# A change to a kernel

A Trainium2 kernel in raw Bass. Each change is traced through the code before it is run; then its result is given, and at the end why.

## The inputs

From the reference program:

~~~python
kernel_name = 'mk_lm_tower_d2_tok_ids256_r4_019969'
~~~

The reference program's inputs, by name, type and shape:

~~~text
x: int32 [64, 256]
L0_tok_emb_2: float32 [125000, 64]
L0_tok_emb_3: float32 [125000, 64]
L0_tok_emb_4: float32 [125000, 64]
L0_attn_kw1: float32 [64, 64]
L0_attn_kb1: float32 [64]
L0_attn_kw2: float32 [32, 64]
L0_attn_kb2: float32 [32]
L0_attn_qw1: float32 [64, 64]
L0_attn_qb1: float32 [64]
L0_attn_qw2: float32 [32, 64]
L0_attn_qb2: float32 [32]
L0_attn_vw: float32 [64, 64]
L0_attn_vb: float32 [64]
L0_ffn_W_gat: float32 [64, 16]
L0_ffn_att_src: float32 [4, 4]
L0_ffn_att_dst: float32 [4, 4]
L0_ffn_b_gat: float32 [16]
L0_ffn_ln_gamma: float32 [16]
L0_ffn_ln_beta: float32 [16]
L0_ffn_W1: float32 [4, 64, 128]
L0_ffn_b1: float32 [4, 128]
L0_ffn_W2: float32 [4, 128, 64]
L0_ffn_b2: float32 [4, 64]
L0_ffn_edge_index: int32 [2, 262144]
L1_attn_W_qkv: float32 [192, 64]
L1_attn_b_qkv: float32 [192]
L1_attn_kln_w: float32 [16, 1, 4]
L1_attn_kln_b: float32 [16, 1, 4]
L1_attn_vln_w: float32 [16, 1, 4]
L1_attn_vln_b: float32 [16, 1, 4]
L1_attn_W_proj: float32 [64, 64]
L1_attn_b_proj: float32 [64]
L1_ffn_attention_mask: float32 [8, 1, 1, 1024]
L1_ffn_wr: float32 [64, 1]
L1_ffn_br: float32 [1]
L1_ffn_w1: float32 [64, 256]
L1_ffn_b1: float32 [256]
L1_ffn_w2: float32 [256, 64]
L1_ffn_b2: float32 [64]
~~~

## The kernel

This version passes the check below. Parts that the changes do not touch are left out, as marked.

~~~python
from contextlib import ExitStack
import concourse.bass as bass
from concourse import mybir
ALU = mybir.AluOpType
ACT = mybir.ActivationFunctionType
AX = mybir.AxisListType
F32 = mybir.dt.float32
BF16 = mybir.dt.bfloat16
I32 = mybir.dt.int32
U32 = mybir.dt.uint32
P = 128
B, T, D = 64, 256, 64
M = B * T
TILES = M // P
# ... lines 15 to 17 left out
ST = 4
SB = ST // 2
SLOTS = TILES // ST
TURNS = SLOTS // 2
SN = ST * P
# ... lines 23 to 29 left out
EXPERTS, HEADS = 4, 4
HID = 2 * D
KEY_BASE = 1 << 29
ROW = 24
# ... lines 34 to 36 left out
KEEP = T // 2 - 1
# ... lines 38 to 43 left out
CONST, CONST_N = columns([
    ("ident", 128), ("causal", 384), ("fold", 1), ("sin_scale", 1),
    ("sin_bias", 1), ("eps", 1), ("iota", 128), ("bit_sign", 7), ("before", 128), ("embed", 512),
# ... lines 47 to 49 left out
WEIGHT, WEIGHT_N = columns([
    ("k_w1", 128), ("q_w1", 128), ("k_w2", 128), ("q_w2", 128), ("v_w", 128), ("k_b1", 1), ("q_b1", 1), ("k_b2", 1), ("q_b2", 1), ("v_b", 64),
# ... lines 52 to 57 left out
class Chain:
    def __init__(self, eng, sem):
        self.eng, self.sem, self.base, self.n = eng, sem, 0, 0
    def step(self, ins):
        ins.then_inc(self.sem, 1)
        self.n += 1
    def settle(self):
        self.eng.wait_ge(self.sem, self.base + self.n)
# ... lines 66 to 70 left out
    def end(self, turns):
        assert self.n == self.per_turn, (self.n, self.per_turn)
        self.base, self.n = 0, self.start + turns * self.per_turn
def pause(eng, sem, value, spent):
    eng.wait_ge(sem, value)
    eng.sem_inc(spent, 1)
# ... lines 77 to 87 left out
def exact_rows(do, v, to, row, part, rest, kept, C):
    for n in range(3):
        do(v.tensor_copy(to, row if n == 0 else rest))
        do(v.tensor_copy(part, to))
        do(v.tensor_tensor(rest, row if n == 0 else rest, part, ALU.subtract))
        if n == 0:
            do(v.tensor_scalar(kept, part, C("ident")[:, 0:1], None, ALU.mult))
        else:
            do(v.scalar_tensor_tensor(out=kept, in0=part, scalar=C("ident")[:, n:n + 1], in1=kept, op0=ALU.mult, op1=ALU.add))
# ... lines 97 to 111 left out
def ln_root(nc, mem, act, s_sums, s_root):
    act.wait_ge(s_sums, 1)
    nc.scalar.activation(mem["rstd"][:], mem["rstd"][:], ACT.Sqrt, scale=1.0 / D, bias=mem["C"]("eps")).then_inc(s_root, 1)
def ln_finish(nc, mem, dve, s_sums, s_root):
    dve.sem_inc(s_sums, 1)
    dve.wait_ge(s_root, 1)
    nc.vector.reciprocal(mem["rstd"][:], mem["rstd"][:])
def staggered(eng, step, stages, chain=None, per_turn=0):
    def edge(n):
        step([n - s if 0 <= n - s < SLOTS else None for s in range(stages)], n % 2)
    first = stages + (stages % 2)
    for n in range(first):
        edge(n)
    turns = (SLOTS - first) // 2
    with eng.Fori(0, turns) as i:
        if chain is not None:
            chain.turn(i, per_turn)
        for r in range(2):
            step([i * 2 + (first + r - s) for s in range(stages)], r)
        if chain is not None:
            chain.end(turns)
    for n in range(SLOTS, SLOTS + stages - 1):
# ... lines 134 to 141 left out
BLOCKS = 8
SIDES = TILES // BLOCKS
ROWS_T = CHUNKS * PC
ET = 2
EN = ET * P
ESLOTS = TILES // ET
pool_cols = lambda t: t.rearrange("p (n c) -> p n c", c=CH)[:, :, 0:GC]
# ... lines 149 to 156 stand in the diff
    with ExitStack() as ctx:
        sb = lambda name, shape, dt=F32: ctx.enter_context(nc.sbuf_tensor("fr_" + name, shape, dt))
        ps = lambda name, shape: ctx.enter_context(nc.psum_tensor("fr_" + name, shape, F32))
        sems = []
        def sem(name):
            sems.append(ctx.enter_context(nc.semaphore("fr_" + name)))
            return sems[-1]
        low = hash_space[0:B]
        triple = lambda ap: ap.rearrange("b (n t) -> b n t", n=3)
        hashes, quot, quotf = triple(low[:, 0:3 * T]), triple(low[:, 3 * T:6 * T].bitcast(I32)), triple(low[:, 6 * T:9 * T])
        idf, idi = low[:, 9 * T:10 * T + 3], low[:, 10 * T + 4:11 * T + 4].bitcast(I32)
        rows = sb("rows", [P, TILES, 3], I32)
        ring = sb("ring", [P, RINGS, 3, ST, D])
        ends = late[:, 0:2 * COLS].rearrange("p (two c) -> p two c", two=2)
# ... lines 171 to 175 left out
        x0, x1 = sb("x0", [P, 2, SB, D]), sb("x1", [P, ST, D])
        xt = sb("xt", [P, T])
        hid, u, phi = sb("hid", [P, 2, T]), sb("u", [P, 2, T]), sb("phi", [P, 2, T])
        val, sm = sb("val", [P, 2, SB, D]), sb("sm", [P, SB, 384])
        junk, spare = sb("junk", [P, 2, ST, D]), sb("spare", [P, 1])
        away, var, std = (sb(n, [P, 2, TILES]) for n in ("away", "var", "std"))
        wx, wide = sb("wx", [P, 2, ROW]), sb("wide", [P, 2, 16])
        tab = sb("tab", [P, TILES, ROW])
        rest = sb("rest", [P, BLOCKS, 4, 16])
# ... lines 185 to 199 stand in the diff
            sem(n) for n in ("emb", "ev", "std0", "std1", "x0", "x1", "xtp", "xt", "x1p", "x1t", "wx"))
        s_hid_p, s_hid, s_v, s_val, s_ph, s_u, s_fold, s_phi, s_sc, s_sm, s_out, s_res, s_tab_p, s_tab = (
            sem(n) for n in ("hidp", "hid", "v", "val", "ph", "u", "fold", "phi", "sc", "sm", "out", "res", "tabp", "tab"))
        ident = C("ident")
        kept = {"k": keys, "t": tops}
        slot = lambda s: slice(s * ST, s * ST + ST)
# ... lines 206 to 212 stand in the diff
        @block.sync
        def _(sp):
            sp.dma_start(idi, ids).then_inc(s_ids, 16)
            sp.dma_start(c[:], consts).then_inc(s_const, 16)
            sp.dma_start(ends, edges.rearrange("two (p c) -> p two c", p=P)).then_inc(s_edges, 16)
            sp.dma_start(w[:], weights).then_inc(s_weights, 16)
            def store(s):
                sp.wait_ge(s_tab, s + 1)
                sp.dma_start(table_dram.rearrange("(t p) r -> p t r", p=P)[:, slot(s)], tab[:, slot(s)]).then_inc(s_tab_w, 16)
# ... lines 222 to 233 left out
            for s in range(24, SLOTS):
                store(s)
            sp.wait_ge(s_tab_w, 16 * SLOTS)
            sp.wait_ge(s_keys, 16)
        @block.gpsimd
        def _(pool):
            nc.gpsimd.iota(nodes, pattern=[[-1, COLS]], base=EDGES - 1, channel_multiplier=-COLS).then_inc(s_iota, 1)
            pool.wait_ge(s_rows, 1)
            for s in range(SLOTS):
# ... lines 243 to 245 left out
                for n in range(3):
                    for t in range(ST):
                        pool.indirect_dma_start(
                            out=ring[:, r, n, t, :], out_offset=None, in_=tables[n],
                            in_offset=bass.IndirectOffsetOnAxis(ap=rows[:, s * ST + t, n:n + 1].bitcast(U32), axis=0),
                        ).then_inc(s_landed[r], 16)
        @block.scalar
        def _(act):
# ... lines 254 to 256 left out
            def one_set():
                ch.step(a.activation(spare[:], C("zero"), ACT.Silu)); ch.settle()
            def evict(s):
                act.wait_ge(s_emb, s + 1)
                for t in range(ST):
                    at = (t % 2) * P + (t // 2) * D
                    ins = a.activation(h[:, s * ST + t], p_emb[:, at:at + D], ACT.Copy, accum_out=away[:, 0, s * ST + t:s * ST + t + 1])
                    if t == ST - 1:
                        ins.then_inc(s_ev, 1)
                act.wait_ge(s_ev, s + 1)
            def squares(s, ln):
                ch.step(a.activation(away[:, ln, slot(s)], away[:, ln, slot(s)], ACT.Copy, scale=-1.0 / D)); ch.settle()
                for t in range(ST):
                    col = slice(s * ST + t, s * ST + t + 1)
                    ch.step(a.activation(junk[:, ln, t], h[:, s * ST + t], ACT.Square, bias=away[:, ln, col], accum_out=var[:, ln, col]))
                ch.settle()
            def root(s, ln):
# ... lines 274 to 288 stand in the diff
                if is_slot(s):
                    act.wait_ge(s_xt_p, s + 1)
                    a.activation(xt[:], p_xt, ACT.Copy).then_inc(s_xt, 1)
# ... lines 292 to 299 stand in the diff
                        ins = a.activation(h[:, before * ST + t], out_p[:, t], ACT.Copy, accum_out=away[:, 1, before * ST + t:before * ST + t + 1])
# ... lines 301 to 321 stand in the diff
            v = nc.vector
            ch.step(v.memset(idf[:, 0:3], 0.0))
            dve.wait_ge(s_ids, 16)
            ch.step(v.tensor_copy(idf[:, 3:], idi))
            ch.settle()
            for n in range(3):
                power = float(PRIME ** (n + 1) % VOCAB)
                earlier = idf[:, 3:] if n == 0 else hashes[:, n - 1, :]
                ch.step(v.scalar_tensor_tensor(out=hashes[:, n, :], in0=idf[:, 2 - n:2 - n + T], scalar=power, in1=earlier, op0=ALU.mult, op1=ALU.add))
# ... lines 331 to 339 left out
            v.tensor_copy(rows[:].rearrange("p (b two) n -> p n two b", two=2),
                          idx_t.rearrange("p (n two) b -> p n two b", two=2)).then_inc(s_rows, 1)
# ... lines 342 to 352 left out
            turns = [0]
            done = [0]
            at = [0]
            def score_weights():
                dve.wait_ge(s_weights, 16)
                gat = W("w_gat").rearrange("p (two f) -> p two f", two=2)
                ch.step(v.tensor_copy(wx[:, :, 0:16], gat))
                for n, name in enumerate(("att_src", "att_dst")):
                    ch.step(v.tensor_tensor(wide[:], gat, repeat(W(name), 2), ALU.mult)); ch.settle()
                    ch.step(v.tensor_reduce(wx[:, :, 16 + 4 * n:20 + 4 * n], wide[:].rearrange("p two (h e) -> p two h e", e=EXPERTS), AX.X, ALU.add)); ch.settle()
                dve.sem_inc(s_wx, 1)
            def normed(s, ln):
                dve.wait_ge((s_std0, s_std1)[ln], s + 1)
                ch.step(v.reciprocal(std[:, ln, slot(s)], std[:, ln, slot(s)])); ch.settle()
                for t in range(ST):
                    col = slice(s * ST + t, s * ST + t + 1)
                    to = x1[:, t] if ln else x0[:, t % 2, t // 2]
                    ins = v.tensor_scalar(to, h[:, s * ST + t], away[:, ln, col], std[:, ln, col], ALU.add, ALU.mult)
                ins.then_inc((s_x0, s_x1)[ln], 1)
            def split(j):
                tiles = slice(j * 32, j * 32 + 32)
                block_rows = tab[:, tiles, 0:16].rearrange("p (h k) f -> p k h f", k=BLOCKS)
                part = lambda n: parts[:, n, :, j * 64:j * 64 + 64].rearrange("p k (h f) -> p k h f", f=16)
                dve.wait_ge(s_tab, j * 8 + 8)
                ch.step(v.tensor_copy(part(0), block_rows)); ch.settle()
                ch.step(v.tensor_tensor(rest[:], block_rows, part(0), ALU.subtract)); ch.settle()
                ch.step(v.tensor_copy(part(1), rest[:])); ch.settle()
# ... lines 380 to 406 stand in the diff
            def exchange(arr, step, lo_from=None):
                pairs = lambda t: t.rearrange("p (n two d) -> p n two d", two=2, d=step)
                a = pairs(kept[arr][now[0]])
                left, right = a[:, :, 0, :], a[:, :, 1, :]
                o = pairs(kept[arr][1 - now[0]])
                if lo_from is not None:
                    left = pairs(lo_from)[:, :, 0, :]
                    ch.step(v.tensor_copy(right, pairs(lo_from)[:, :, 1, :]))
                    ch.settle()
# ... lines 416 to 421 stand in the diff
                    between(done[0])
            def turn(arr):
                turns[0] += 1
                dve.sem_inc(s_turn_go, 1)
                if arr == "k":
                    between(done[0] + 0.8)
                dve.wait_ge(s_turned, turns[0])
                return turned[:, 0:COLS if arr == "k" else P]
# ... lines 430 to 452 left out
            for k in range(1, 19):
# ... lines 454 to 456 left out
                elif k <= 10:
# ... lines 458 to 460 left out
                elif k == 11:
                    negate(cur[:, 0:COLS // 2], C("bit_sign")[:, 0:1])
                    negate(cur[:, COLS // 2:], C("flip")[:, 0:1])
                elif k < 18:
# ... lines 465 to 478 left out
            dve.sem_inc(s_sorted, 1)
# ... lines 480 to 483 left out
            dve.sem_inc(s_sorted, 1)
            src, side, keep, starts, drop, hi, lo = (mem[n] for n in ("src", "side", "keep", "starts", "drop", "hi", "lo"))
            few = tmp[:, 0:ROWS_T].rearrange("p (n c) -> p n c", c=PC)
            def prepare(part):
                if part == 0:
# ... lines 489 to 495 left out
                if part == 1:
# ... lines 497 to 499 left out
                if part == 2:
                    ch.step(v.tensor_scalar(tmp, key, 14, 1, ALU.logical_shift_right, ALU.bitwise_and)); ch.settle()
                    ch.step(v.tensor_copy(keep, tmp)); ch.settle()
                    ch.step(v.tensor_scalar(starts, keep, -1.0, 1.0, ALU.mult, ALU.add)); ch.settle()
                    ch.step(v.tensor_scalar(drop, starts, -BIG, None, ALU.mult))
                    ch.step(v.tensor_reduce(mem["has_start"][:], starts, AX.X, ALU.max))
                    ch.step(v.tensor_copy(mem["first_keep"][:], keep[:, 0:1]))
                    ch.step(v.memset(mem["zeros"][:], 0.0))
            ready = 0
            while at[0] < STEPS * 3:
# ... lines 510 to 516 stand in the diff
                prepare(ready)
                ready += 1
            split(3)
            ch.settle()
        @block.tensor
        def _(pe):
            pe.wait_ge(s_const, 16)
            pe.wait_ge(s_hash, 1)
            for n in range(3):
                for half in range(2):
# ... lines 527 to 535 stand in the diff
            def turn_at(stages):
                done, nth = 0, 0
                for n, (arr, top) in enumerate(PHASES[:-1]):
                    extra = 1 if n == 18 else 0
                    if top > 11:
                        for first in (0, top - 7):
                            if nth == turns[0] and done + first <= stages:
                                turn(arr, (done + first + extra) % 2)
                            nth += 1
                    done += top
                for n in range(2):
                    if nth + n == turns[0] and stages > STAGES_OF_SORT:
                        turn("t", n)
            def embed(s):
# ... lines 550 to 558 stand in the diff
                        mm = pe.matmul(p_emb[:, half * P:half * P + P], scale,
                                       ring[:, r, n].rearrange("p (b two) d -> p two b d", two=2)[:, half], start=(n == 0), stop=(n == 2))
                mm.then_inc(s_emb, 1)
# ... lines 562 to 586 stand in the diff
                        k, q = (phi[b * D:b * D + D, kq] for kq in range(2))
# ... lines 588 to 625 stand in the diff
    with ExitStack() as ctx:
        sb = lambda name, shape, dt: ctx.enter_context(nc.sbuf_tensor(name, shape, dt))
        sem = lambda name: ctx.enter_context(nc.semaphore("es_" + name))
        ps = lambda name, shape: ctx.enter_context(nc.psum_tensor(name, shape, F32))
        C, W, xts, parts = mem["C"], mem["W"], mem["xts"], mem["parts"]
        src, side, keep, starts, drop, hi, lo, within = (mem[n] for n in ("src", "side", "keep", "starts", "drop", "hi", "lo", "within"))
        away = sb("es_away", [P, 2, PC * P], F32)
        hot = sb("es_hot", [P, 2, 2, OH, P], BF16)
        pick = sb("es_pick", [P, 2, 2, BLOCKS, 4 * P], BF16)
        turned = pick[:, 0, 1].rearrange("p k n -> p (k n)").bitcast(F32)[:, 0:5 * P]
# ... lines 636 to 638 left out
        row0 = sb("es_row0", [P, ROW], F32)
        got = sb("es_got", [P, 2, CH, ROW], F32)
# ... lines 641 to 646 left out
        st = sb("es_st", [P, 2, CH + 1, ROW], F32)
        hid, y = sb("ex_hid", [P, 2, EN], F32), sb("ex_y", [P, ET, EXPERTS * D], F32)
        counts, iota = ps("es_counts", [P, 512])[:, 0:P], ps("es_iota", [P, 512])[:, 0:P]
        p_hid, p_y = ps("ex_phid", [P, 2, EN]), ps("ex_py", [P, ET, EXPERTS * D])
        p_got = ps("es_pgot", [P, PAIRS, 512])
        s_hid_p, s_hid, s_y_p, s_y, s_y_out = (sem(n) for n in ("hidp", "hid", "yp", "y", "yout"))
        s_dve, s_act, s_first, s_row0, s_diff, s_ex, s_state, s_spent, s_hot, s_used = (
            sem(n) for n in ("dve", "act", "first", "row0", "diff", "ex", "state", "spent", "hot", "used"))
        s_turned_p, s_turned, s_rows, s_pick, s_got_p, s_taken = (
            sem(n) for n in ("turnedp", "turned", "rows", "pick", "gotp", "taken"))
        s_landed, s_free, s_stored, s_away = ([sem(n + "0"), sem(n + "1")] for n in ("landed", "free", "stored", "away"))
# ... lines 658 to 660 left out
        def _(sp):
            states = state_dram.rearrange("(p c) r -> p c r", p=P)
            for r in range(2):
                sp.sem_inc(s_stored[r], 16)
            sp.sem_inc(s_y_out, 16)
            def load(n, r):
                sp.dma_start(away[:, r], rows[bass.ds(n, 1), :].broadcast_to([P, PC * P])).then_inc(s_away[r], 16)
            sp.wait_ge(s_turned, 2)
            by_block = sorted_keys[0:4 * P * P].rearrange("(b c p) -> c b p", b=4, p=P)
            sp.dma_start(by_block, turned[:, 0:4 * P].rearrange("c (b p) -> c b p", p=P)).then_inc(s_rows, 16)
            sp.dma_start(sorted_keys[4 * P * P:ROWS_T * P].rearrange("(c p) -> c p", p=P), turned[0:ROWS_T - 4 * P, 4 * P:5 * P]).then_inc(s_rows, 16)
# ... lines 672 to 705 left out
        def _(act):
# ... lines 707 to 710 left out
            a.activation(turned[:, 0:4 * P], p_turned[:, 0:4 * P], ACT.Copy).then_inc(s_turned, 1)
            a.activation(turned[0:last, 4 * P:5 * P], p_turned[0:last, 4 * P:5 * P], ACT.Copy).then_inc(s_turned, 1)
            def squares(r, half):
                for k in range(BLOCKS):
                    a.activation(pick[:, r, half, k], away[:, r, half * 4 * P:half * 4 * P + 4 * P], ACT.Square, bias=C("away")[:, k:k + 1]).then_inc(s_act, 1)
            def ones(nth, r, half):
                pause(act, s_act, nth * BLOCKS, s_spent)
                a.activation(pick[:, r, half], pick[:, r, half], ACT.Relu, scale=-1.0, bias=C("ones")).then_inc(s_pick, 1)
            act.wait_ge(s_rows, 32)
            for n in range(2):
                act.wait_ge(s_away[n], 16)
                for half in range(2):
                    squares(n, half)
                    ones(n * 2 + half + 1, n, half)
            def turn(i, with_experts, picks=2):
                for r in range(2):
                    c = i * 2 + r
                    if r < picks:
                        pause(act, s_away[r], i * 16 + 32, s_spent)
                        pause(act, s_got_p, c * PAIRS + 2, s_spent)
                        squares(r, 0)
                    if with_experts:
                        pause(act, s_hid_p, c * EXPERTS + 2, s_spent)
                        for n in range(2):
                            a.activation(hid[:, n], p_hid[:, n], ACT.Gelu, bias=W("e_b1")[:, n:n + 1]).then_inc(s_hid, 1)
# ... lines 736 to 739 left out
                    if with_experts:
                        pause(act, s_hid_p, c * EXPERTS + 4, s_spent)
                        for n in range(2):
                            pause(act, s_y_p, c * EXPERTS + n + 1, s_spent)
                            a.activation(hid[:, n], p_hid[:, n], ACT.Gelu, bias=W("e_b1")[:, n + 2:n + 3]).then_inc(s_hid, 1)
                    if r < picks:
                        pause(act, s_got_p, c * PAIRS + 4, s_spent)
                        squares(r, 1)
# ... lines 748 to 758 left out
        def _(pe):
            pe.wait_ge(s_first, 1)
            pe.matmul(counts, hot[:, 0, 0, 0, :], hot[:, 0, 1, 0, :], start=True, stop=False, skip_group_check=True).then_inc(s_used, 2)
            for b in range(5):
                n = min(P, ROWS_T - b * P)
                mm = pe.transpose(p_got[:].rearrange("p q n -> p (q n)")[0:n, b * P:b * P + P], within[:, b * P:b * P + n], C("ident"))
            mm.then_inc(s_turned_p, 1)
            def pair(n, r, q, first=False):
# ... lines 767 to 770 left out
                for c in range(2):
                    at = (q % 2) * 2 + c
                    for k in range(BLOCKS):
                        for part in range(3):
# ... lines 775 to 777 left out
            def expert(c, n):
# ... lines 779 to 781 left out
                mm.then_inc(s_hid_p, 1)
# ... lines 783 to 792 left out
            pe.wait_ge(s_turned, 2)
            pe.sem_inc(s_y, 1)
# ... lines 795 to 829 left out
            pe.matmul(counts, hot[:, 0, 0, 0, :], mem["zeros"][:], start=False, stop=True, skip_group_check=True).then_inc(s_used, 1)
        @block.vector
        def _(dve):
# ... lines 833 to 837 left out
            dve.sem_inc(s_first, 1)
# ... lines 839 to 845 left out
            def take(n, r, q):
                pause(dve, s_got_p, n * PAIRS + q + 1, s_spent)
                ch.step(v.tensor_tensor(prod[:], p_got[:, q].rearrange("p (c h f) -> p c h f", c=2, f=16), spread(own[:, 2 * q:2 * q + 2, :], 16), ALU.mult)); ch.settle()
                dve.sem_inc(s_taken, 1)
# ... lines 850 to 866 left out
            def turn(i, takes=2):
                for r in range(2):
# ... lines 869 to 900 left out
                    dve.sem_inc(s_free[r], 1)
# ... lines 902 to 904 left out
                    dve.sem_inc(s_state, 1)
# ... lines 906 to 922 left out
            ch.step(v.tensor_copy(mem["last"][:], st[:, 1, CH, :]))
# ... lines 924 to 926 left out
def join_runs(nc, mem, state_dram, end_dram):
    C = mem["C"]
    with ExitStack() as ctx:
        sb = lambda name, shape, dt: ctx.enter_context(nc.sbuf_tensor("jr_" + name, shape, dt))
        ps = lambda name, shape: ctx.enter_context(nc.psum_tensor("jr_" + name, shape, F32))
        sem = lambda name: ctx.enter_context(nc.semaphore("jr_" + name))
# ... lines 933 to 945 left out
        s_dve, s_total, s_pre, s_end, s_end_t, s_endd, s_pos, s_posok, s_row, s_wide, s_tr, s_ex, s_exd, s_car, s_back, s_ex2, s_ex2d, s_new, s_scat = (
            sem(n) for n in ("dve", "total", "pre", "end", "endt", "endd", "pos", "posok", "row", "wide", "tr", "ex", "exd", "car", "back", "ex2", "ex2d", "new", "scat"))
        block = ctx.enter_context(nc.Block())
        @block.vector
        def _(dve):
# ... lines 951 to 967 left out
            dve.sem_inc(s_wide, 1)
# ... lines 969 to 984 left out
            dve.sem_inc(s_car, 1)
# ... lines 986 to 1000 left out
            dve.sem_inc(s_ex2, 1)
# ... lines 1002 to 1008 left out
            dve.sem_inc(s_new, 1)
        @block.tensor
        def _(pe):
            pe.wait_ge(s_total, 1)
            pe.matmul(p_pre[:], C("before"), total[:], start=True, stop=True).then_inc(s_pre, 1)
            pe.wait_ge(s_end, 1)
            pe.transpose(p_end[:], end_f[:], C("ident")).then_inc(s_end_t, 1)
# ... lines 1016 to 1043 left out
def gate(nc, mem, state_dram, y_dram):
    h, xc, mean, rstd, C, W = mem["h"], mem["xc"], mem["mean"], mem["rstd"], mem["C"], mem["W"]
# ... lines 1046 to 1048 left out
    with ExitStack() as ctx:
        sb = lambda name, shape, dt=F32: ctx.enter_context(nc.sbuf_tensor("gt_" + name, shape, dt))
        sem = lambda name: ctx.enter_context(nc.semaphore("gt_" + name))
# ... lines 1052 to 1063 left out
        s_pool, s_spent, s_dve, s_var, s_std, s_t, s_exp, s_gates, s_last, s_xc, s_sq, s_used, s_sums, s_root = (
            sem(n) for n in ("pool", "spent", "dve", "var", "std", "t", "exp", "gates", "last", "xc", "sq", "used", "sums", "root"))
        s_landed, s_free, s_y = ([sem(n + "0"), sem(n + "1")] for n in ("landed", "free", "y"))
# ... lines 1067 to 1069 left out
        def _(sp):
            sp.sem_inc(s_used, 2)
# ... lines 1072 to 1077 left out
        def _(pool):
            for r in range(2):
                pool.sem_inc(s_free[r], 1)
# ... lines 1081 to 1089 left out
        def _(act):
            with act.Fori(0, TURNS) as i:
                for r in range(2):
                    pause(act, s_var, i * 2 + r + 1, s_spent)
                    nc.scalar.activation(sd[:], sd[:], ACT.Sqrt, scale=1.0 / 16, bias=C("eps")).then_inc(s_std, 1)
# ... lines 1095 to 1103 left out
            nc.scalar.activation(rstd[:], rstd[:], ACT.Sqrt, scale=1.0 / D, bias=C("eps")).then_inc(s_root, 1)
        @block.vector
        def _(dve):
# ... lines 1107 to 1112 left out
            with dve.Fori(0, TURNS) as i:
                ch.turn(i, 2 * GATE_STEPS)
                for r in range(2):
# ... lines 1116 to 1120 left out
                    dve.sem_inc(s_free[r], 1)
# ... lines 1122 to 1152 left out
                    dve.sem_inc(s_gates, 1)
# ... lines 1154 to 1159 left out
                    dve.sem_inc(s_spent, 1)
# ... lines 1161 to 1167 left out
def graph_experts(nc, mem, ids, tables, edges, consts, weights, sorted_keys, table_dram, state_dram, end_dram, y_dram):
    with ExitStack() as ctx:
# ... lines 1170 to 1173 left out
        with nc.sbuf_tensor("late", [P, 4 * COLS], I32) as late, nc.sbuf_tensor("hash_space", [P, 3 * TILES * 16 // 2], F32) as hash_space:
# ... lines 1175 to 1187 left out
def head_attention(nc, mem):
    h, xc, rstd, C, W = mem["h"], mem["xc"], mem["rstd"], mem["C"], mem["W"]
    NG = SB * 2 * H1
    with ExitStack() as ctx:
        sb = lambda name, shape: ctx.enter_context(nc.sbuf_tensor("a1_" + name, shape, F32))
        ps = lambda name, shape: ctx.enter_context(nc.psum_tensor("a1_" + name, shape, F32))
        sem = lambda name: ctx.enter_context(nc.semaphore("a1_" + name))
        x, xt, qt, rt = sb("x", [P, 2, 2, SB, D]), sb("xt", [P, 2, T]), sb("qt", [P, 2, T]), sb("rt", [P, 2, T])
# ... lines 1196 to 1198 left out
        bias = ctx.enter_context(nc.sbuf_tensor("a1_bias", [P, SB * 2 * D + D], BF16))
        ones = ctx.enter_context(nc.sbuf_tensor("a1_ones", [P, P], BF16))
        part, rest, kept = (sb(n, [P, SB * 2 * D + D]) for n in ("part", "rest", "kept"))
        gj, sq_h = sb("gj", [P, 2, 2, SB, D]), sb("sqh", [P, ST, D])
        p_xt, p_q, p_kvm, p_o, p_prj = (ps("p" + n, [P, 512]) for n in ("xt", "q", "kvm", "o", "prj"))
        p_kv = [ps("pkv%d" % r, [P, 512]) for r in range(2)]
        s_bias, s_x, s_hx, s_xt_p, s_xt, s_q_p, s_q, s_kv_p, s_sq, s_var, s_std, s_norm, s_kv, s_kvm_p, s_kvm, s_o, s_rt, s_p, s_gj, s_dve, s_pool, s_sums, s_root, s_spent = (
            sem(n) for n in ("bias", "x", "hx", "xtp", "xt", "qp", "q", "kvp", "sq", "var", "std", "norm", "kv", "kvmp", "kvm", "o", "rt", "p", "gj", "dve", "pool", "sums", "root", "spent"))
# ... lines 1207 to 1213 left out
        def _(dve):
# ... lines 1215 to 1219 left out
            def step(slots, r):
# ... lines 1221 to 1229 left out
                if last is not None:
                    ln_centre(do, lambda: dve.sem_inc(s_spent, 1), v, mem, at(last))
# ... lines 1232 to 1237 left out
                if last is not None:
                    ln_squares(do, lambda: dve.sem_inc(s_spent, 1), v, mem, at(last), sq_h[:])
                if products is not None:
                    pause(dve, s_o, products + 1, s_spent)
                    v.tensor_tensor(rt[:, r], p_o[:, 0:T], xt[:, r], ALU.add).then_inc(s_rt, 1)
# ... lines 1243 to 1255 left out
            dve.sem_inc(s_bias, 1)
# ... lines 1257 to 1259 left out
        def _(pool):
            def step(slots, r):
# ... lines 1262 to 1266 left out
                if qkv is not None:
                    pause(pool, s_norm, qkv + 1, s_spent)
                    nc.gpsimd.tensor_tensor(halves(o), halves(o), repeat(W("kv_ln_w"), 2), ALU.mult).then_inc(s_pool, 1)
                    pause(pool, s_pool, qkv + 1, s_spent)
                    nc.gpsimd.tensor_tensor(halves(o), halves(o), repeat(W("kv_ln_b"), 2), ALU.add).then_inc(s_kv, 1)
            staggered(pool, step, STAGES)
        @block.tensor
        def _(pe):
            def step(slots, r):
# ... lines 1276 to 1284 left out
                if qkv is not None:
                    pe.matmul(p_q[:, 0:T], W("q_w"), xt[:, o], start=True, stop=True).then_inc(s_q_p, 1)
                if products is not None:
# ... lines 1288 to 1292 left out
                    pe.matmul(p_o[:, 0:T], kvm[:], qt[:, r], start=True, stop=True).then_inc(s_o, 1)
# ... lines 1294 to 1313 left out
        def _(act):
            a = nc.scalar
            def step(slots, r):
                new, qkv, products, _ = slots
                o = 1 - r
                if qkv is not None:
# ... lines 1320 to 1322 left out
                    a.activation(qt[:, o], p_q[:, 0:T], ACT.Identity, bias=W("q_b")).then_inc(s_q, 1)
                    pause(act, s_var, qkv + 1, s_spent)
                    a.activation(sd[:], sd[:], ACT.Sqrt, scale=1.0 / (C1 - 1)).then_inc(s_std, 1)
                if new is not None:
# ... lines 1327 to 1329 left out
                    a.activation(xt[:, r], p_xt[:, 0:T], ACT.Copy).then_inc(s_xt, 1)
                if products is not None:
                    pause(act, s_p, products + 1, s_spent)
                    a.activation(gj[:, r].rearrange("p two b d -> p (two b d)"), p_prj[:, 0:ST * D], ACT.Gelu).then_inc(s_gj, 1)
            staggered(act, step, STAGES)
            ln_root(nc, mem, act, s_sums, s_root)
def route(nc, mem):
    xc, rstd, C, W = mem["xc"], mem["rstd"], mem["C"], mem["W"]
    Q = TILES // 4
    ROUNDS = (KEEP + 7) // 8
    with ExitStack() as ctx:
        sb = lambda name, shape: ctx.enter_context(nc.sbuf_tensor("rt_" + name, shape, F32))
        ps = lambda name, shape: ctx.enter_context(nc.psum_tensor("rt_" + name, shape, F32))
        sem = lambda name: ctx.enter_context(nc.semaphore("rt_" + name))
# ... lines 1344 to 1347 left out
        s_dve, s_w, s_w_p, s_kept, s_kept_p = (sem(n) for n in ("dve", "w", "wp", "kept", "keptp"))
        block = ctx.enter_context(nc.Block())
        @block.vector
        def _(dve):
# ... lines 1352 to 1361 left out
            v.tensor_scalar(rw[:], rw[:], W("route_b"), None, ALU.add).then_inc(s_w, 1)
# ... lines 1363 to 1391 left out
def depth_mlp(nc, mem):
    h, xc, rstd, C, W = mem["h"], mem["xc"], mem["rstd"], mem["C"], mem["W"]
    with ExitStack() as ctx:
        sb = lambda name, shape: ctx.enter_context(nc.sbuf_tensor("m_" + name, shape, F32))
        ps = lambda name, shape: ctx.enter_context(nc.psum_tensor("m_" + name, shape, F32))
        sem = lambda name: ctx.enter_context(nc.semaphore("m_" + name))
        mem["kept"] = sb("kept", [P, TILES])
        route(nc, mem)
        x, xt, hid = sb("x", [P, 2, 2, SB, D]), sb("xt", [P, 2, T]), sb("hid", [P, 2, 2, SN])
        y = sb("y", [P, ST, D])
        kept = mem["kept"]
        p_xt, p_hid, p_y = ps("pxt", [P, 512]), [ps("phid%d" % m, [P, SB, 512]) for m in range(2)], [ps("py%d" % r, [P, 512]) for r in range(2)]
        y_p = lambda r: p_y[r][:, 0:ST * D].rearrange("p (t d) -> p t d", d=D)
        s_x, s_hx, s_xt_p, s_xt, s_hid_p, s_hid, s_y_p, s_dve, s_taken, s_spent = (
            sem(n) for n in ("x", "hx", "xtp", "xt", "hidp", "hid", "yp", "dve", "taken", "spent"))
# ... lines 1407 to 1411 left out
        def _(dve):
# ... lines 1413 to 1417 left out
            def step(slots, r):
                new, _, before, last = slots
# ... lines 1420 to 1425 left out
                if last is not None:
                    pause(dve, s_y_p, last + 1, s_spent)
                    do(v.tensor_tensor(y[:], y_p(o), repeat(W("m_b2"), ST), ALU.add))
                    dve.sem_inc(s_taken, 1)
# ... lines 1430 to 1441 left out
        def _(pe):
            def step(slots, r):
# ... lines 1444 to 1449 left out
                if hidden is not None:
                    for m in range(2):
                        for b in range(SB):
                            mm = pe.matmul(p_hid[m][:, b, 0:T], W("m_w1")[b * D:b * D + D, m * P:m * P + P], xt[b * D:b * D + D, o], start=True, stop=True)
                        mm.then_inc(s_hid_p, 1)
# ... lines 1455 to 1468 left out
        def _(act):
            def step(slots, r):
                new, hidden = slots[:2]
                o = 1 - r
                if hidden is not None:
                    for m in range(2):
                        pause(act, s_hid_p, hidden * 2 + m + 1, s_spent)
                        nc.scalar.activation(hid[:, o, m].rearrange("p (b t) -> p b t", b=SB), p_hid[m][:, :, 0:T], ACT.Gelu_apprx_tanh, bias=W("m_b1")[:, m:m + 1]).then_inc(s_hid, 1)
                if new is not None:
                    pause(act, s_xt_p, new + 1, s_spent)
                    nc.scalar.activation(xt[:, r], p_xt[:, 0:T], ACT.Copy).then_inc(s_xt, 1)
            staggered(act, step, STAGES)
def lm_tower_kernel(nc, ids, emb_2, emb_3, emb_4, edges, consts, weights, scratch, out):
    sorted_keys, table_dram, state_dram, top_dram, wt_dram, end_dram, y_dram = scratch
    with ExitStack() as ctx:
# ... lines 1484 to 1494 left out
        with nc.semaphore("s_out") as s_out, nc.Block() as block:
            @block.sync
            def _(sp):
                sp.dma_start(out.rearrange("b (two p) d -> p b two d", p=P), h[:].rearrange("p (b two) d -> p b two d", two=2)).then_inc(s_out, 16)
# ... lines 1499 to 1533 left out
        both = np.zeros((2 * m.shape[0], 2 * m.shape[1]), m.dtype)
# ... lines 1535 to 1575 left out
~~~

## The check

Each version is built for the chip and then run in the instruction-level simulator with its race detector on. The run must end, and the outputs must be finite and agree with the reference within bounds. A version can fail by a data race, a semaphore race, a deadlock, NaN or inf, wrong values, a read of memory that it has not written, or a refusal by the build. The simulator fills memory that was never written with NaN and refuses most reads of bytes that still belong to an earlier tile.

## Change 1, to the kernel above

~~~diff
--- before.py
+++ after.py
@@ -149,8 +149,9 @@
 pe_cols = lambda t: t.rearrange("p (n c) -> p n c", c=CH)[:, :, GC:]
 RINGS = 5
 STAGES_OF_SORT = 189
+PARTS_AT = (0.0, 1.75, 4.6)
 def step_time(s):
-    return 7 + 6.4 * s if s < 9 else 64.6 + 5.56 * (s - 9)
+    return 11 + 6.3 * s if s < 9 else 67.7 + 5.5 * (s - 9)
 def front(nc, mem, ids, tables, edges, consts, weights, sorted_keys, table_dram):
     c, w, h, C, W = mem["c"], mem["w"], mem["h"], mem["C"], mem["W"]
     hash_space, late, parts, xts = mem["hash_space"], mem["late"], mem["parts"], mem["xts"]
@@ -185,15 +186,15 @@
         turned = ps("turned", [P, COLS])
         p_a, p_b, p_c, p_d = (ps("p" + n, [P, 512]) for n in "abcd")
         idx_t = p_a[:, 0:6 * B].rearrange("p (n b) -> p n b", b=B)
-        p_emb, p_xt, p_x1, p_tab = p_a[:, 0:T], p_a[:, T:], p_a[:, 0:T], p_a[:, T:T + ST * ROW]
+        p_emb, p_xt, p_x1, p_tab = turned[:, 0:T], p_a[:, T:], p_a[:, 0:T], p_a[:, T:T + ST * ROW]
         p_hid, p_ph = (p[:].rearrange("p (kq t) -> p kq t", kq=2) for p in (p_b, p_c))
         p_sc = (p_b, p_c)
-        p_v, p_o = p_d[:, 0:T], p_d[:, T:]
+        p_v, p_o = turned[:, 512:512 + T], p_d[:, T:]
         out_p = p_o.rearrange("p (t d) -> p t d", d=D)
         s_const, s_ids, s_edges, s_weights = sem("const"), sem("ids"), sem("edges"), sem("weights")
         s_dve, s_act, s_hash, s_idx_t, s_rows, s_iota = sem("dve"), sem("act"), sem("hash"), sem("idxt"), sem("rows"), sem("iota")
         s_landed = [sem("landed%d" % r) for r in range(RINGS)]
-        s_turn_go, s_turned = sem("turngo"), sem("turned")
+        s_turn_go, s_turned, s_turn_read = sem("turngo"), sem("turned"), sem("turnread")
         s_tops, s_tops_back, s_sorted = sem("tops"), sem("topsback"), sem("sorted")
         s_tops_w, s_low_w, s_keys, s_tab_w = sem("topsw"), sem("loww"), sem("keys"), sem("tabw")
         s_emb, s_ev, s_std0, s_std1, s_x0, s_x1, s_xt_p, s_xt, s_x1_p, s_x1t, s_wx = (
@@ -206,7 +207,7 @@
         PHASES = [("k", top) for top in range(1, 19)] + [("k", 18), ("t", 14)]
         final, final_top = (sum(range(1, 19)) + 1 + 18) % 2, 14 % 2
         is_slot = lambda s: 0 <= s < SLOTS
-        STEPS = SLOTS + 2
+        STEPS = SLOTS + 3
         top_dram = mem["top_dram"]
         stage = ExitStack()
         block = stage.enter_context(nc.Block())
@@ -274,15 +275,11 @@
                 a.activation(std[:, ln, slot(s)], var[:, ln, slot(s)], ACT.Sqrt, scale=1.0 / D, bias=C("eps")).then_inc((s_std0, s_std1)[ln], 1)
             evict(0)
             squares(0, 0)
+            root(0, 0)
+            one_set()
             act.wait_ge(s_weights, 16)
             for s in range(STEPS):
-                before, last = s - 1, s - 2
-                if is_slot(s):
-                    root(s, 0)
-                if is_slot(last):
-                    root(last, 1)
-                if s < STEPS - 1:
-                    one_set()
+                before, last = s - 1, s - 3
                 if is_slot(before):
                     act.wait_ge(s_fold, before + 1)
                     a.activation(phi[:], u[:], ACT.Sin, scale=C("sin_scale"), bias=C("sin_bias")).then_inc(s_phi, 1)
@@ -292,8 +289,26 @@
                 if is_slot(last):
                     act.wait_ge(s_x1_p, last + 1)
                     a.activation(xts[:, last * 2:last * 2 + 2], p_x1.rearrange("p (t n) -> p t n", t=2), ACT.Copy).then_inc(s_x1t, 1)
+                if is_slot(s):
+                    act.wait_ge(s_hid_p, s * 2 + 2)
+                    for kq in range(2):
+                        a.activation(hid[:, kq], p_hid[:, kq], ACT.Tanh, bias=W("q_b1" if kq else "k_b1")).then_inc(s_hid, 1)
+                if is_slot(s + 1):
+                    evict(s + 1)
+                    squares(s + 1, 0)
+                if is_slot(last):
                     act.wait_ge(s_tab_p, last + 1)
                     a.activation(tab[:, slot(last)], p_tab.rearrange("p (t r) -> p t r", r=ROW), ACT.Copy).then_inc(s_tab, 1)
+                if is_slot(s):
+                    act.wait_ge(s_ph, s * 2 + 2)
+                    for kq in range(2):
+                        a.activation(u[:, kq], p_ph[:, kq], ACT.Tanh, bias=W("q_b2" if kq else "k_b2")).then_inc(s_u, 1)
+                if is_slot(s + 1):
+                    root(s + 1, 0)
+                if is_slot(s - 2):
+                    root(s - 2, 1)
+                if is_slot(s):
+                    one_set()
                 if is_slot(before):
                     act.wait_ge(s_out, before + 1)
                     for t in range(ST):
@@ -301,21 +316,10 @@
                         if t == ST - 1:
                             ins.then_inc(s_res, 1)
                     act.wait_ge(s_res, before + 1)
+                    squares(before, 1)
                 if is_slot(s):
-                    act.wait_ge(s_hid_p, s * 2 + 2)
-                    for kq in range(2):
-                        a.activation(hid[:, kq], p_hid[:, kq], ACT.Tanh, bias=W("q_b1" if kq else "k_b1")).then_inc(s_hid, 1)
                     act.wait_ge(s_v, s + 1)
                     a.activation(val[:].rearrange("p two b d -> p (two b d)"), p_v, ACT.Copy).then_inc(s_val, 1)
-                    act.wait_ge(s_ph, s * 2 + 2)
-                    for kq in range(2):
-                        a.activation(u[:, kq], p_ph[:, kq], ACT.Tanh, bias=W("q_b2" if kq else "k_b2")).then_inc(s_u, 1)
-                if is_slot(s + 1):
-                    evict(s + 1)
-                if is_slot(before):
-                    squares(before, 1)
-                if is_slot(s + 1):
-                    squares(s + 1, 0)
         @block.vector
         def _(dve):
             ch = Chain(dve, s_dve)
@@ -380,27 +384,27 @@
                 ch.step(v.tensor_tensor(rest[:], rest[:], part(1), ALU.subtract)); ch.settle()
                 ch.step(v.tensor_copy(part(2), rest[:])); ch.settle()
             def attention(s, part):
-                if part == 0 and is_slot(s - 1):
-                    dve.wait_ge(s_u, (s - 1) * 2 + 2)
-                    v.scalar_tensor_tensor(out=u[:], in0=u[:], scalar=C("fold"), in1=u[:], op0=ALU.mult, op1=ALU.max).then_inc(s_fold, 1)
-                if part == 2 and s == 0:
-                    score_weights()
-                if part == 1:
+                if part == 0:
                     if is_slot(s):
                         normed(s, 0)
-                    if is_slot(s - 2):
-                        normed(s - 2, 1)
-                if part == 2:
+                    if is_slot(s - 3):
+                        normed(s - 3, 1)
+                if part == 1:
                     if is_slot(s - 1):
                         for b in range(SB):
                             dve.wait_ge(s_sc, (s - 1) * SB + b + 1)
                             v.tensor_tensor(sm[:, b], p_sc[b][:, 0:384], C("causal"), ALU.mult).then_inc(s_sm, 1)
+                    if s == 0:
+                        score_weights()
                     if s % 8 == 3 and s > 8:
                         split(s // 8 - 1)
+                if part == 2 and is_slot(s):
+                    dve.wait_ge(s_u, s * 2 + 2)
+                    v.scalar_tensor_tensor(out=u[:], in0=u[:], scalar=C("fold"), in1=u[:], op0=ALU.mult, op1=ALU.max).then_inc(s_fold, 1)
             def between(stages):
                 while at[0] < STEPS * 3:
                     s, part = divmod(at[0], 3)
-                    if step_time(s) + part * 1.6 > stages:
+                    if step_time(s) + PARTS_AT[part] > stages:
                         break
                     attention(s, part)
                     at[0] += 1
@@ -416,6 +420,8 @@
                 ch.step(v.tensor_tensor(o[:, :, 0, :], left, right, ALU.min))
                 ch.step(v.tensor_tensor(o[:, :, 1, :], left, right, ALU.max))
                 ch.settle()
+                if lo_from is not None:
+                    dve.sem_inc(s_turn_read, 1)
                 now[0] = 1 - now[0]
                 if arr == "k":
                     done[0] += 1
@@ -510,7 +516,7 @@
                 s, part = divmod(at[0], 3)
                 attention(s, part)
                 at[0] += 1
-                if s >= SLOTS - 1 and ready < 3 and (part == 2 or s >= SLOTS):
+                if s >= SLOTS - 1 and ready < 3 and part != 1:
                     prepare(ready)
                     ready += 1
             while ready < 3:
@@ -527,9 +533,14 @@
                     mm = pe.transpose(idx_t[:, n * 2 + half, :], hashes[:, n, half * P:half * P + P], ident[0:B, 0:B])
             mm.then_inc(s_idx_t, 1)
             turns = [0]
+            embeds = [0]
+            values = [0]
             def turn(arr, buffer):
                 turns[0] += 1
                 pe.wait_ge(s_turn_go, turns[0])
+                pe.wait_ge(s_ev, embeds[0])
+                if values[0]:
+                    pe.wait_ge(s_val, values[0])
                 for b in range((COLS if arr == "k" else P) // P):
                     mm = pe.transpose(turned[:, b * P:b * P + P], kept[arr][buffer][:, b * P:b * P + P], ident)
                 mm.then_inc(s_turned, 1)
@@ -550,9 +561,10 @@
                 r = s % RINGS
                 pe.wait_ge(s_landed[r], (s // RINGS + 1) * (3 * ST * 16))
                 if s >= 1:
-                    pe.wait_ge(s_xt, s)
-                if s >= 3:
-                    pe.wait_ge(s_tab, s - 2)
+                    pe.wait_ge(s_ev, s)
+                if turns[0]:
+                    pe.wait_ge(s_turn_read, turns[0])
+                embeds[0] += 1
                 for half in range(2):
                     for n in range(3):
                         scale = C("embed")[:, (3 if half else n) * P:(4 if half else n + 1) * P]
@@ -562,25 +574,17 @@
             embed(0)
             pe.wait_ge(s_weights, 16)
             for s in range(STEPS):
-                before, last = s - 1, s - 2
+                before, last = s - 1, s - 3
                 t = step_time(s)
-                turn_at(t + 1.75)
+                turn_at(t + 0.1)
                 if is_slot(s):
                     pe.wait_ge(s_x0, s + 1)
-                    pe.wait_ge(s_ev, s + 1)
+                    if s >= 4:
+                        pe.wait_ge(s_tab, s - 3)
                     for half in range(2):
                         mm = pe.transpose(p_xt[:, half * P:half * P + P], x0[:, half].rearrange("p b d -> p (b d)"), ident)
                     mm.then_inc(s_xt_p, 1)
-                if is_slot(last):
-                    pe.wait_ge(s_x1, last + 1)
-                    if is_slot(s):
-                        pe.wait_ge(s_xt, s + 1)
-                    else:
-                        pe.wait_ge(s_tab, last)
-                    for two in range(2):
-                        mm = pe.transpose(p_x1[:, two * P:two * P + P], x1[:, 2 * two:2 * two + 2].rearrange("p two d -> p (two d)"), ident)
-                    mm.then_inc(s_x1_p, 1)
-                turn_at(t + 2.3)
+                turn_at(t + 0.9)
                 if is_slot(before):
                     pe.wait_ge(s_phi, before + 1)
                     for b in range(SB):
@@ -588,38 +592,57 @@
                         pe.matmul(p_sc[b][:, 0:256], k[:, 0:P], q, start=True, stop=True)
                         pe.matmul(p_sc[b][:, 256:384], k[:, P:T], q[:, P:T], start=True, stop=True).then_inc(s_sc, 1)
                 if is_slot(last):
+                    pe.wait_ge(s_x1, last + 1)
+                    if is_slot(s):
+                        pe.wait_ge(s_xt, s + 1)
+                    elif last >= 1:
+                        pe.wait_ge(s_tab, last)
+                    for two in range(2):
+                        mm = pe.transpose(p_x1[:, two * P:two * P + P], x1[:, 2 * two:2 * two + 2].rearrange("p two d -> p (two d)"), ident)
+                    mm.then_inc(s_x1_p, 1)
+                if is_slot(before):
+                    if before >= 1:
+                        pe.wait_ge(s_res, before)
+                    pe.wait_ge(s_val, before + 1)
+                    pe.matmul(p_o, ident, h[:, slot(before)].rearrange("p t d -> p (t d)"), start=True, stop=False, skip_group_check=True)
+                turn_at(t + 2.2)
+                if is_slot(s):
+                    pe.wait_ge(s_xt, s + 1)
+                    if is_slot(before):
+                        pe.wait_ge(s_sm, before * SB + 2)
+                    for kq in range(2):
+                        pe.matmul(p_hid[:, kq], W("q_w1" if kq else "k_w1"), xt[:], start=True, stop=True).then_inc(s_hid_p, 1)
+                turn_at(t + 2.9)
+                if is_slot(s + 1):
+                    embed(s + 1)
+                if is_slot(last):
                     pe.wait_ge(s_x1t, last + 1)
                     pe.wait_ge(s_wx, 1)
                     for two in range(2):
                         mm = pe.matmul(p_tab[:, two * 2 * ROW:two * 2 * ROW + 2 * ROW], xts[:, last * 2 + two], wx[:].rearrange("p two r -> p (two r)"), start=True, stop=True)
                     mm.then_inc(s_tab_p, 1)
-                turn_at(t + 3.25)
+                turn_at(t + 3.6)
+                if is_slot(s):
+                    for kq in range(2):
+                        pe.wait_ge(s_hid, s * 2 + kq + 1)
+                        pe.matmul(p_ph[:, kq], W("q_w2" if kq else "k_w2"), hid[:, kq], start=True, stop=True).then_inc(s_ph, 1)
+                turn_at(t + 4.2)
                 if is_slot(before):
-                    pe.wait_ge(s_val, before + 1)
-                    pe.matmul(p_o, ident, h[:, slot(before)].rearrange("p t d -> p (t d)"), start=True, stop=False, skip_group_check=True)
                     for b in range(SB):
                         pe.wait_ge(s_sm, before * SB + b + 1)
                         pe.matmul(out_p[:, 2 * b, :], sm[:, b, 0:P], val[:, 0, b, :], start=False, stop=True, skip_group_check=True)
                         pe.matmul(out_p[:, 2 * b + 1, :], sm[:, b, P:2 * P], val[:, 0, b, :], start=False, stop=False, skip_group_check=True)
                         mm = pe.matmul(out_p[:, 2 * b + 1, :], sm[:, b, 2 * P:3 * P], val[:, 1, b, :], start=False, stop=True, skip_group_check=True)
                     mm.then_inc(s_out, 1)
-                turn_at(t + 3.6)
+                turn_at(t + 5.0)
                 if is_slot(s):
-                    pe.wait_ge(s_xt, s + 1)
-                    for kq in range(2):
-                        pe.matmul(p_hid[:, kq], W("q_w1" if kq else "k_w1"), xt[:], start=True, stop=True).then_inc(s_hid_p, 1)
-                    if is_slot(before):
-                        pe.wait_ge(s_res, before + 1)
+                    if turns[0]:
+                        pe.wait_ge(s_turn_read, turns[0])
+                    values[0] += 1
                     pe.matmul(p_v, C("ones_row")[0:1], repeat(W("v_b")[0:1], ST), start=True, stop=False, skip_group_check=True)
                     for half in range(2):
                         mm = pe.matmul(p_v[:, half * P:half * P + P], xt[:, half * P:half * P + P], W("v_w"), start=False, stop=(half == 1), skip_group_check=True)
                     mm.then_inc(s_v, 1)
-                    for kq in range(2):
-                        pe.wait_ge(s_hid, s * 2 + kq + 1)
-                        pe.matmul(p_ph[:, kq], W("q_w2" if kq else "k_w2"), hid[:, kq], start=True, stop=True).then_inc(s_ph, 1)
-                turn_at(t + 5.0)
-                if is_slot(s + 1):
-                    embed(s + 1)
         stage.close()
         clear(nc, sems)
 def edge_stream(nc, mem, sorted_keys, table_dram, state_dram, y_dram):
~~~

### Trace

1. Hunks in order.
 - `PARTS_AT` is new, and `step_time` is refitted (11 + 6.3s below 9, then 67.7 + 5.5(s-9)).
 - `p_emb` moves from `p_a` to `turned[:, 0:T]`; `p_v` moves from `p_d` to `turned[:, 512:512+T]`. `s_turn_read` is added.
 - `STEPS` becomes SLOTS + 3 = 35, since `last` becomes s-3.
 - ACT step reordered: phi, xt, xts, hid, evict/squares(s+1), tab, u, root(s+1,0), root(s-2,1), one_set, residual, squares(before,1), val.
 - DVE parts regrouped: normed in 0; sm, weights and split in 1; fold(s) in 2. `exchange` increments `s_turn_read`. The `prepare` condition changes.
 - PE: `turn` gains waits on `s_ev` and `s_val`; embed waits change; the step is reordered with new `turn_at` points.

2. Banks. The 18 sort phases over 128 partitions imply COLS = 2048, so `turned` is four banks and `p_a` to `p_d` take the other four. Nothing grows. `p_emb` lies in bank 0 of `turned` and `p_v` (column 512) starts exactly at bank 1. PE writing `p_v` while ACT reads `p_emb` is therefore two banks.

3. Can a turn overwrite an unread embed or value? `turn` waits `s_ev >= embeds[0]` and `s_val >= values[0]`. At s=8 (t=61.4), the turn at stage 66 fires at `turn_at(t + 5.0)` = 66.4, since 65.6 was too small. embeds = 10, values = 8. Evict(9) and val(7) must both have finished. Closed.

4. Can an embed or value overwrite `turned` while DVE reads it? Both wait `s_turn_read >= turns[0]`. The increment follows the final `ch.settle()` after min and max, the last reads of `lo_from` in `exchange`. It needs each turn to feed exactly one exchange with `lo_from`; the callers are in left-out lines 430 to 483. The PE list gives 16 key turns plus 2 top turns. The printed text shows no other reader.

5. Reuse between slots: embed(s) waits `s_ev >= s`, which is slot s-1 read. p_v(s) follows this step's wait `s_val >= before + 1` = s, which is val(s-1) read. Both cover the start=True clears in those banks, and no turn sits inside either matmul group.

6. Deadlock by PE work placed ahead of a turn at stage D. A segment after `turn_at(a)` precedes the turn only if D > a. DVE does every part with time <= D+0.8 before waiting for `s_turned`. x0 needs part 0 (t) against a = t+0.1. Scores need the fold of s-1, long past. hid needs sm, part 1 at t+1.75, against a = t+2.2. Each needed part comes earlier than a, so earlier than D.

7. Does the turn's own ACT wait reach forward? A turn at t+3.6 needs evict(s+1); ACT reaches it after phi, xt, xts and hid, all issued by PE already. A turn at the next step's t+0.1 needs val(s); ACT first needs s_ph, s_tab_p and s_out for that step, all issued before p_v(s). No DVE part beyond part 1(s) is needed.

8. Opposite direction: DVE holding off the read while PE is blocked at an embed or value.
 - Embed(s+1) is blocked only for D <= t+2.9; parts up to t+3.7 are then ahead of the read. Part 2 at t+4.6 is not among them, and part 1 needs scores, already issued.
 - p_v(s) is blocked for D <= t+5.0; parts up to t+5.8 are ahead, which for 5.5-long steps includes part 0 of s+1 at t+5.5. It needs root(s+1,0) and root(s-2,1). ACT does these after u(s) but before the residual and val(s). So it does not need p_v(s). Closed by that ACT order.
 - Part 2(8) lands on 66.0 exactly, against D = 66. Rounding either way is harmless: ph(8) is in the segment after 65.0.

9. Top turns: `stages > 189` first holds at s=31, 188.7+0.9 = 189.6. embeds = 32, values = 31. DVE has done part 0(31) at 188.7. p_v(31) then waits 18 reads, after which DVE proceeds to (31,1). SP's left-out lines 222 to 233 store some slots below 24; tab(23) is produced in step 26, before this point. The exact interleaving is not printed.

10. Bank `p_a`: xt(s) waits `s_tab >= s-3` from s=4, so slot s-4 has been copied. x1 waits `s_xt >= s+1`, or in the tail (s=32: last=29) `s_tab >= 29`, slot 28 copied. p_tab waits `s_x1t`, and xt was already read. No concurrent read in that bank.

11. `p_b`/`p_c`: scores in step s follow last step's `s_hid` waits and `s_phi` (which follows fold, which follows both u reads). hid(s) waits `s_sm >= before*2+2`; ph follows. Clean.

12. `p_d` now holds only `p_o`. The identity matmul starts the group after `s_res >= before`, slot before-1 read. The sm matmuls add later in the same step. Does anything between clear its bits? p_hid, p_emb, p_tab, p_ph and turns are in other banks. The Trainium skill's PSUM page limits a first-matmul clear to its own bank, so the partial sum stands. `h` for that slot is overwritten only after `s_out`.

13. SBUF reuse. x1(s-3) is written after std1 from ACT step s-1, which had waited x1_p of slot s-4. x0: std0(s) follows u(s-1), behind xt_p(s-1). val(s) follows the wait on s_out of before. sm: PE's scores come after the earlier out matmuls, in program order. xt(s) is written after xt_p(s), behind p_v(s-1) on PE. u(s) follows ACT's phi read through PE's wait on `s_phi` and then ACT's wait on `s_hid_p`. phi is rewritten after s_out of the previous slot.

14. Ends. s=2..33 gives root 1 for slots 0..31, squares(31,1) at s=32, normed(31,1) and tab(31) at s=34. Splits at s=11, 19, 27 need tabs 8, 16, 24; slots 7, 15, 23 are done in steps 10, 18, 26. split(3) follows the loop. `prepare` runs at (31,2), (32,0), (32,2), in the same order. score_weights at s=0 precedes s_wx at s=3.

15. Weighing: no printed line gives a fault. The riskiest new access is the embed and value writes into `turned` beside the sort's transposes; `pe.wait_ge(s_turn_read, turns[0])` and the waits in `turn` close it. What remains is the hidden turn callers and SP's order, where a miscount could hang or race. The forecast is a pass.

Verdict before the run: it passes the check (chance of passing: 86 in 100).

### Result

The version passed the check. It also gave the right result on a Trainium2 chip.

## Why change 1 passed

A near version failed with a data race:

~~~text
PsumBankConflict: PSUM bank conflict (core 0): Activation READ(fr_pd) and the earlier PE WRITE(fr_pd) both use PSUM bank 7, partitions 0-31, and nothing orders them: the earlier instruction is PE instruction #51 and engine Activation is only synchronized with PE instructions through #50.
Prior Instruction I-4366 :  PE Matmult out=[dt.float32@fr_pd_set:[[512, 128], [1, 256]]] in=[dt.float32@weights_set+644:[[4220, 1], [0, 4], [1, 64]], dt.float32@consts_set+1557:[[1693, 1], [1, 128]]] start_tensor_calc=True stop_tensor_calc=False tile_size=(32, 128) tile_position=(0, 0) 
[cut]
~~~

From that version to this one (the hunks that bear on the fault; 4 others are left out):

~~~diff
--- before.py
+++ after.py
@@ -187,13 +187,13 @@
         p_a, p_b, p_c, p_d = (ps("p" + n, [P, 512]) for n in "abcd")
         idx_t = p_a[:, 0:6 * B].rearrange("p (n b) -> p n b", b=B)
-        p_emb, p_xt, p_x1, p_tab = p_a[:, 0:T], p_a[:, T:], p_a[:, 0:T], p_a[:, T:T + ST * ROW]
+        p_emb, p_xt, p_x1, p_tab = turned[:, 0:T], p_a[:, T:], p_a[:, 0:T], p_a[:, T:T + ST * ROW]
         p_hid, p_ph = (p[:].rearrange("p (kq t) -> p kq t", kq=2) for p in (p_b, p_c))
         p_sc = (p_b, p_c)
-        p_v, p_o = p_d[:, 0:T], p_d[:, T:]
+        p_v, p_o = turned[:, 512:512 + T], p_d[:, T:]
         out_p = p_o.rearrange("p (t d) -> p t d", d=D)
         s_const, s_ids, s_edges, s_weights = sem("const"), sem("ids"), sem("edges"), sem("weights")
         s_dve, s_act, s_hash, s_idx_t, s_rows, s_iota = sem("dve"), sem("act"), sem("hash"), sem("idxt"), sem("rows"), sem("iota")
         s_landed = [sem("landed%d" % r) for r in range(RINGS)]
-        s_turn_go, s_turned = sem("turngo"), sem("turned")
+        s_turn_go, s_turned, s_turn_read = sem("turngo"), sem("turned"), sem("turnread")
         s_tops, s_tops_back, s_sorted = sem("tops"), sem("topsback"), sem("sorted")
         s_tops_w, s_low_w, s_keys, s_tab_w = sem("topsw"), sem("loww"), sem("keys"), sem("tabw")
@@ -421,4 +421,6 @@
                 ch.step(v.tensor_tensor(o[:, :, 1, :], left, right, ALU.max))
                 ch.settle()
+                if lo_from is not None:
+                    dve.sem_inc(s_turn_read, 1)
                 now[0] = 1 - now[0]
                 if arr == "k":
@@ -532,7 +534,12 @@
             mm.then_inc(s_idx_t, 1)
             turns = [0]
+            embeds = [0]
+            values = [0]
             def turn(arr, buffer):
                 turns[0] += 1
                 pe.wait_ge(s_turn_go, turns[0])
+                pe.wait_ge(s_ev, embeds[0])
+                if values[0]:
+                    pe.wait_ge(s_val, values[0])
                 for b in range((COLS if arr == "k" else P) // P):
                     mm = pe.transpose(turned[:, b * P:b * P + P], kept[arr][buffer][:, b * P:b * P + P], ident)
@@ -628,4 +637,7 @@
                 turn_at(t + 5.0)
                 if is_slot(s):
+                    if turns[0]:
+                        pe.wait_ge(s_turn_read, turns[0])
+                    values[0] += 1
                     pe.matmul(p_v, C("ones_row")[0:1], repeat(W("v_b")[0:1], ST), start=True, stop=False, skip_group_check=True)
                     for half in range(2):
~~~

The place most easily broken is the bank under the value matmuls. The passing kernel had `p_v, p_o = p_d[:, 0:T], p_d[:, T:]` and guarded the `p_v` write with `pe.wait_ge(s_res, before + 1)`. The change drops that wait. Right after the attention matmuls increment `s_out`, PE may start `p_v` while Activation still copies `out_p` in the residual.

The near version shows this. PE #51 writes 256 columns of `fr_pd` from offset 0, reading weights as `[0, 4], [1, 64]`, which is the `repeat(W("v_b")[0:1], ST)` matmul. Activation is synchronized only through #50. The message does not print the colliding read, but the `val` copy waits on `s_v`, which comes after #51, so the read is the residual copy of `out_p`, which waits only on `s_out`. The columns are disjoint, but the bank is one. The rule comes from the message and from the Trainium skill's PSUM page: two engines may not use one bank and quadrant unordered.

Here `p_v` is `turned[:, 512:512 + T]`, so `p_d` holds only `p_o`. The move creates a second risk against the sort's transposes. `turn` closes one side with `s_ev >= embeds[0]` and `s_val >= values[0]`. The waits on `s_turn_read`, incremented after `ch.settle()`, close the other. Slot reuse is held by `s_ev >= s` and `s_val >= before + 1`.

The trace in hindsight. The forecast was right. Steps 3 to 5 decide it for `turned`; step 12's "`p_d` now holds only `p_o`" is the fact that removes the near version's conflict, though no step tests the dropped `pe.wait_ge(s_res, before + 1)`.
Step 9 is false in "p_v(31) then waits 18 reads, after which DVE proceeds to (31,1)". In step 31, `p_hid` first waits `s_sm >= 30 * 2 + 2 = 62`, which (31,1) supplies, and `p_v` comes later, so (31,1) precedes `p_v(31)`.
Steps 4 and 9 rested on left-out lines: the callers of `turn` and SP's early stores. The pass settles both in the simulator, and the chip run gave the right result too.

To carry over. When a change removes a wait before a PE write into PSUM, list every other engine's reads and writes of that whole bank, not just of those columns. If the target is moved to a shared bank instead, check ordering both ways with its other user.
